# A change to a kernel

A Trainium2 kernel in raw Bass. Each change is traced through the code before it is run; then its result is given, and at the end why.

## The inputs

The reference program's inputs, by name, type and shape:

~~~text
L0_attn_a_hidden_states: float32 [2, 2048, 256]
L0_attn_a_Wq: float32 [256, 256]
L0_attn_a_Wk: float32 [256, 256]
L0_attn_a_Wv: float32 [256, 256]
L0_attn_a_Wc: float32 [256, 256]
L0_attn_a_terrace_mix: float32 [64]
L0_attn_a_index_decays: float32 [16, 64]
L0_attn_a_mega_decays: float32 [16]
L0_attn_b_w_gate: float32 [256, 4]
L0_attn_b_w_q: float32 [256, 128]
L0_attn_b_w_k: float32 [4, 256, 128]
L0_attn_b_w_v: float32 [4, 256, 256]
L0_attn_b_w_gk1: float32 [4, 256, 16]
L0_attn_b_w_gk2: float32 [4, 16, 128]
L0_attn_b_b_gk: float32 [4, 128]
L0_attn_b_w_ks: float32 [256, 128]
L0_attn_b_w_vs: float32 [256, 256]
L0_attn_b_w_gk1s: float32 [256, 16]
L0_attn_b_w_gk2s: float32 [16, 128]
L0_attn_b_b_gks: float32 [128]
L0_attn_b_w_g: float32 [256, 256]
L0_attn_b_w_o: float32 [256, 256]
L0_attn_b_norm_w: float32 [64]
L0_ffn_gate_w: float32 [16, 256]
L0_ffn_w_gate: float32 [16, 256, 128]
L0_ffn_w_up: float32 [16, 256, 128]
L0_ffn_w_down: float32 [16, 128, 256]
L0_ffn_ws_gate: float32 [256, 128]
L0_ffn_ws_up: float32 [256, 128]
L0_ffn_ws_down: float32 [128, 256]
~~~

## The kernel

This version passes the check below. Parts that the changes do not touch are left out, as marked.

~~~python
import numpy as np
import concourse.bass as bass
from concourse import mybir
from contextlib import ExitStack
F32 = mybir.dt.float32
BF16 = mybir.dt.bfloat16
U32 = mybir.dt.uint32
ALU = mybir.AluOpType
ACT = mybir.ActivationFunctionType
AX = mybir.AxisListType
ds = bass.ds
P = 128
B, L, D = 2, 2048, 256
T = B * L
# ... lines 15 to 37 left out
    def sem(self, name):
        self.sems.append(self.nc.alloc_semaphore(self.tag + name))
        return self.sems[-1]
# ... lines 41 to 43 left out
def wait_here(eng, sem, value, passed):
    eng.wait_ge(sem, value)
# ... lines 46 to 53 left out
def phase_project(nc, x, wq, wk, wv, q_parts, k_parts, q_full, k_tok, v_tok):
    with ExitStack() as ctx:
        m = Mem(nc, ctx, "pj_")
        G = 4
        W = G * P
# ... lines 59 to 69 left out
        hT = m.sb("hT", [P, 2, KC, W])
        full = m.sb("full", [P, 2, 4, W])
        part = m.sb("part", [P, 2, 4, 3, W], BF16)
# ... lines 73 to 81 left out
        s_T, s_hT, s_qk, s_full = (m.sem(k) for k in ("T", "hT", "qk", "full"))
# ... lines 83 to 89 left out
        def _(sp):
            for n in range(NS):
                sp.dma_start(x_s[:, n, :, :], x[n * W:(n + 1) * W, :].rearrange("(t p) d -> p t d", p=P)
                             ).then_inc(x_in[n], 16)
                if n == 0:
                    sp.dma_start(wqk_s[:, 1, :, :], wk).then_inc(w_in, 16)
                    sp.dma_start(wqk_s[:, 0, :, :], wq).then_inc(w_in, 16)
                    sp.dma_start(wv_s[:, :, :], wv).then_inc(w_in, 16)
            for n in range(NS):
                b, st, u = n // NSB, n % NSB, n % 2
                for i, j in enumerate(ORDER):
# ... lines 101 to 108 left out
                    sp.dma_start(dst[:, b * D + half:b * D + half + P, st * W:(st + 1) * W].rearrange("s p t -> p s t"),
                                 part[:, u, j, :, :]).then_inc(stored[u], 16)
# ... lines 111 to 122 left out
        def _(pool):
# ... lines 124 to 130 left out
            for n in range(NS):
                u = n % 2
                for j in range(2):
                    pool.wait_ge(s_c0, 4 * n + j + 3)
                    pool.tensor_tensor(rest[:, u, j, :], full[:, u, j, :], part[:, u, j, 0, :], ALU.subtract).then_inc(g_r, 1)
                for j in range(2):
                    pool.wait_ge(s_c1, 4 * n + j + 3)
                    pool.tensor_tensor(part[:, u, j, 2, :], rest[:, u, j, :], part[:, u, j, 1, :], ALU.subtract).then_inc(g_p2, 1)
        @block.vector
        def _(dve):
# ... lines 141 to 157 left out
            for n in range(NS):
# ... lines 159 to 161 left out
                for i, j in ((0, 2), (1, 3)):
                    dve.wait_ge(s_full, 4 * n + i + 1)
                    nc.vector.tensor_copy(part[:, u, j, 0, :], full[:, u, j, :]).then_inc(s_c0, 1)
# ... lines 165 to 168 left out
                for i, j in ((0, 2), (1, 3)):
                    dve.wait_ge(s_r, 2 * n + i + 1)
                    nc.vector.tensor_copy(part[:, u, j, 1, :], rest[:, u, j, :]).then_inc(s_c1, 1)
                for i, j in ((2, 0), (3, 1)):
                    dve.wait_ge(s_full, 4 * n + i + 1)
                    nc.vector.tensor_copy(part[:, u, j, 0, :], full[:, u, j, :]).then_inc(s_c0, 1)
# ... lines 175 to 180 left out
                for i, j in ((2, 0), (3, 1)):
                    dve.wait_ge(g_r, 2 * n + j + 1)
                    nc.vector.tensor_copy(part[:, u, j, 1, :], rest[:, u, j, :]).then_inc(s_c1, 1)
# ... lines 184 to 186 left out
        def _(act):
# ... lines 188 to 199 left out
            def keep_turned(n):
                for k in range(KC):
# ... lines 202 to 204 left out
                    nc.scalar.copy(hT[:, n % 2, k, :], p_T[k][:, :]).then_inc(s_hT, 1)
# ... lines 206 to 294 left out
CH = 1024
# ... lines 296 to 299 left out
def phase_attend(nc, q_parts, k_parts, k_tok, v_tok, terrace_mix, index_decays, mega_decays, Y, kv_dram, x, q_full, wc, kvc,
                 q0, x0, wc_s):
    with ExitStack() as ctx:
        m = Mem(nc, ctx, "at_")
        TW = SEG + P
        KVW = DH * DH + 1
        NHEAD = B * H
        NG = NHEAD * NQ
        PAD = R - 2
        NB = CH // P
        NS_B = 3
# ... lines 311 to 323 left out
        mask = m.sb("mask", [P, 2, 2 * TW], BF16)
# ... lines 325 to 346 left out
        S = [m.ps(f"S{j}", [P, CH]) for j in range(NS_B)]
# ... lines 348 to 354 left out
        s_S, s_mn, s_E = m.sem("S_written"), m.sem("minima"), m.sem("E_done")
# ... lines 356 to 365 left out
        def _(sp):
# ... lines 367 to 370 left out
            def load_qk(n):
                u, slot = n % 2, 0
                for lo, hi in Q_PARTS:
                    for part in range(lo, hi):
                        sp.dma_start(sq[slot * DH:(slot + 1) * DH, u, :],
                                     q_parts[part, n * DH:(n + 1) * DH, :]).then_inc(qk_in[u], 16)
                        slot += 1
                slot = 0
                for part, reps in enumerate(K_REPS):
                    for _ in range(reps):
                        sp.dma_start(sk[slot * DH:(slot + 1) * DH, u, :],
                                     k_parts[part, n * DH:(n + 1) * DH, :]).then_inc(qk_in[u], 16)
# ... lines 383 to 395 left out
            for n in range(NHEAD):
                if n + 2 < NHEAD:
                    sp.wait_ge(s_S, (n + 1) * UH)
# ... lines 399 to 417 left out
        def _(pool):
# ... lines 419 to 436 left out
            pool.memset(mask[:, 1, 0:SEG], MASKED).then_inc(made, 1)
# ... lines 438 to 492 left out
        def _(act):
# ... lines 494 to 514 left out
            def exps(g, k):
                q = g % NQ
                v = unit(g, k)
                s, j, c0, w = units[q][k - 1]
                at = e_at[QUADS[q][s]] + c0
                act.wait_ge(s_mn, v + 1)
                nc.scalar.activation(E[:, at:at + w], S[v % NS_B][:, 0:w], ACT.Exp, bias=mn[:, q, s, 1 + j:2 + j],
                                     scale=-1.0, accum_out=rs[:, q, s, 1 + j:2 + j]).then_inc(s_E, 1)
# ... lines 523 to 525 left out
            def keep_pcs(n):
# ... lines 527 to 529 left out
                nc.scalar.copy(pcs_s[:, :], pcs[:, :]).then_inc(s_pc, 1)
            def keep_pcsT(n):
# ... lines 532 to 534 left out
                nc.scalar.copy(pcsT[:, :], M[:, :]).then_inc(s_pTs, 1)
            def keep_kvr(n):
# ... lines 537 to 539 left out
                nc.scalar.copy(kvr[:, :], M[:, 0:KVW]).then_inc(s_kvr, 1)
# ... lines 541 to 562 left out
        def _(dve):
# ... lines 564 to 570 left out
            def window_minima(g):
                v = unit(g, 0)
                dve.wait_ge(s_S, v + 1)
# ... lines 574 to 577 left out
            def minima(g, k):
# ... lines 579 to 581 left out
                dve.wait_ge(s_S, v + 1)
                nc.vector.tensor_reduce(mn[:, q, s, 1 + j:2 + j], S[v % NS_B][:, 0:w], AX.X, ALU.min).then_inc(s_mn, 1)
# ... lines 584 to 653 left out
        def _(pe):
            pe.wait_ge(made, 10)
            def window(g):
# ... lines 657 to 672 left out
                ins.then_inc(s_S, 1)
            def scores(g, k):
# ... lines 675 to 684 left out
                ins.then_inc(s_S, 1)
# ... lines 686 to 806 left out
def phase_merge(nc, x, q_full, Y, kvc, q0, x0, wc_s, kv_dram, terrace_mix):
    with ExitStack() as ctx:
        m = Mem(nc, ctx, "mg_")
        G = 2
        W = G * P
# ... lines 812 to 827 left out
        s_state, s_lin, s_y, s_T, s_yT, s_zmm, s_z = (m.sem(k) for k in ("state", "lin", "y", "T", "yT", "zmm", "z"))
# ... lines 829 to 872 left out
        def _(act):
            act.wait_ge(cin, 32)
            nc.scalar.activation(tw[:, :], tmix[:, :], ACT.Sigmoid).then_inc(cdone, 1)
            for n in range(NS):
# ... lines 877 to 879 left out
                nc.scalar.copy(yT[:, n % 2, :, :], p_T[n % 2][:, :, :]).then_inc(s_yT, 1)
        @block.vector
        def _(dve):
# ... lines 883 to 885 left out
            def blend(n):
# ... lines 887 to 889 left out
                nc.vector.scalar_tensor_tensor(y[:, n % 2, :], lin[n % 2][:, :], keep[:, 0:1],
                                               Y[:, n * G:(n + 1) * G, :].rearrange("p t d -> p (t d)"), ALU.mult,
                                               ALU.add).then_inc(s_y, 1)
# ... lines 893 to 907 left out
        def _(pe):
            def outputs(n):
# ... lines 910 to 912 left out
                if n >= 2:
                    pe.wait_ge(s_y, n - 1)
# ... lines 915 to 922 left out
            def turn(n):
                if n == 0:
                    pe.wait_ge(made, 5)
                pe.wait_ge(s_y, n + 1)
# ... lines 927 to 951 left out
NE, MH, TOPK = 16, 128, 2
# ... lines 953 to 960 left out
def phase_moe(nc, acc, tw, gate, w_gu, w_down, xs, yb, memory_rows, x_out, tag):
    with ExitStack() as ctx:
# ... lines 963 to 965 left out
        W = G * P
# ... lines 967 to 986 left out
        hT = m.sb("hT", [P, 2, KC, W])
        ex, ex1, sc = m.sb("ex", [P, G, NE]), m.sb("ex1", [P, G, NE]), m.sb("sc", [P, G, NE])
# ... lines 989 to 1000 left out
        before, step_at = m.sb("before", [P, NE]), m.sb("step_at", [P, NE])
# ... lines 1002 to 1015 left out
        bank = [m.ps(f"b{j}", [P, W]) for j in range(8)]
# ... lines 1017 to 1020 left out
        s_T, s_hT, s_log, s_ex, s_chain = (m.sem(k) for k in ("T", "hT", "log", "ex", "chain"))
# ... lines 1022 to 1027 left out
        s_dst, s_xT, s_xTs, s_GU, s_sg, s_hd, s_hT2, s_hTs, s_D, s_y = (
# ... lines 1029 to 1074 left out
        def _(pool):
# ... lines 1076 to 1122 left out
            for t in range(NTILE):
                pool.wait_ge(s_dst, t + 1)
                pool.wait_ge(s_y, t + 1)
# ... lines 1126 to 1130 left out
        def _(act):
# ... lines 1132 to 1144 left out
            for n in range(NS):
                u = n % 2
                for k in range(KC):
# ... lines 1148 to 1150 left out
                    nc.scalar.copy(hT[:, u, k, :], p_T[k][:, :]).then_inc(s_hT, 1)
# ... lines 1152 to 1163 left out
            for t in range(NTILE + 1):
                if t < NTILE:
# ... lines 1166 to 1168 left out
                    nc.scalar.copy(xT[:, t % 2, :, :].rearrange("p k t -> p (k t)"), p_T[t % 2][:, 0:D]).then_inc(s_xTs, 1)
# ... lines 1170 to 1178 left out
        def _(dve):
# ... lines 1180 to 1186 left out
            CH = 10
# ... lines 1188 to 1201 left out
            for n in range(NS):
# ... lines 1203 to 1209 left out
                nc.vector.reciprocal(sc[:, :, :], ex1[:, :, :]).then_inc(s_chain, 1)
                dve.wait_ge(s_chain, n * CH + 2)
                for t in range(G):
                    nc.vector.max(top[:, t, :], sc[:, t, :]).then_inc(s_top, 1)
                dve.wait_ge(s_top, n * (2 * G) + G)
                for t in range(G):
                    nc.vector.max_index(idx[:, t, :], top[:, t, :], sc[:, t, :]).then_inc(s_top, 1)
# ... lines 1217 to 1286 left out
            for t in range(NTILE + 2):
# ... lines 1288 to 1301 left out
                if t >= 2:
# ... lines 1303 to 1306 left out
                    nc.vector.tensor_copy(ysb[:, i % NY, :], p_d[i % 2][:, 0:D]).then_inc(s_y, 1)
# ... lines 1308 to 1317 left out
        def _(pe):
# ... lines 1319 to 1413 left out
            def down(t, at):
                pe.wait_ge(s_hTs, t + 1)
                if t >= 2:
                    pe.wait_ge(s_y, t - 1)
# ... lines 1418 to 1435 left out
NM, MS = 4, 5
GH, GK, GV = 4, 32, 64
# ... lines 1438 to 1440 left out
def phase_route(nc, acc, tw_f, yb, w_gate, gx, hx_dram, hT_dram, tw_dram):
    with ExitStack() as ctx:
# ... lines 1443 to 1445 left out
        W = G * P
# ... lines 1447 to 1460 left out
        hT = m.sb("hT", [P, 2, KC, W])
# ... lines 1462 to 1477 left out
        s_T, s_hT, s_log, s_dist, s_ex, s_chain = (m.sem(k) for k in ("T", "hT", "log", "dist", "ex", "chain"))
# ... lines 1479 to 1511 left out
        def _(pool):
            make_identity(pool, ident, made)
            pool.memset(eps[:, :], LN_EPS).then_inc(made, 1)
            pool.iota(iota_i[:, :], pattern=[[1, NM]], base=0, channel_multiplier=0).then_inc(made, 1)
# ... lines 1516 to 1539 left out
        def _(act):
# ... lines 1541 to 1550 left out
            for n in range(NS):
                u = n % 2
                for k in range(KC):
# ... lines 1554 to 1557 left out
                    nc.scalar.copy(hT[:, u, k, :], p_T[k][:, :]).then_inc(s_hT, 1)
# ... lines 1559 to 1563 left out
        def _(dve):
# ... lines 1565 to 1588 left out
            CH = 12
            stats_of(0)
            scale_of(0)
            for n in range(NS):
# ... lines 1593 to 1621 left out
                nc.vector.tensor_tensor(oh[:, :, :, :].rearrange("p g j e -> p (g j) e"),
                                        iota_m[:, :].unsqueeze(1).to_broadcast([P, G * TOPK, NM]),
                                        idx_f[:, :, :].rearrange("p g j -> p (g j)").unsqueeze(2).to_broadcast(
                                            [P, G * TOPK, NM]), ALU.is_equal).then_inc(s_chain, 1)
# ... lines 1626 to 1658 left out
        def _(pe):
# ... lines 1660 to 1678 left out
            def counts(n):
# ... lines 1680 to 1685 left out
                nc.tensor.matmul(p_c[:, 0:G * NM].rearrange("p (g e) -> p g e", g=G), ones_h[:, :],
                                 run[:, n, :].unsqueeze(1).to_broadcast([P, G, NM]), start=False, stop=False)
                for t in range(1, G):
                    ins = nc.tensor.matmul(p_c[:, 0:t * NM].rearrange("p (g e) -> p g e", e=NM), ones_h[:, :],
                                           sel[:, t:t + 1, :].to_broadcast([P, t, NM]), start=False, stop=(t == G - 1))
# ... lines 1691 to 1695 left out
                if n + 1 < NS:
                    turn(n + 1)
                counts(n)
def phase_gla(nc, gx, hx_dram, w_q, w_k, w_v, w_gk1t, w_gk2, b_gk, yb, o_dram):
    with ExitStack() as ctx:
# ... lines 1701 to 1707 stand in the diff
        BLOCKS = (4, 8, 16, 32, 64)
        BASE, TOP = 0, len(BLOCKS) + 1
        MASKED = (16, 8, 4)
        LEVEL = {s: 1 + i for i, s in enumerate(BLOCKS)}
        FLOOR = -26.0 * GATE_NORM
# ... lines 1713 to 1717 left out
        masks_b = m.sb("masks_b", [P, 4, BK])
        restart = m.sb("restart", [P, UP])
        cvec, cvec_i = m.sb("cvec", [P, U, 1]), m.sb("cvec_i", [P, U, 1], mybir.dt.int32)
        wq, wk = m.sb("wq", [P, KC, P]), m.sb("wk", [P, MS, KC, P])
# ... lines 1722 to 1727 left out
        hT = m.sb("hT", [P, 2, KC, U, P])
# ... lines 1729 to 1735 left out
        V = m.sb("V", [P, 2, U, D])
        A = m.sb("A", [P, 2, GH, 2, P])
        small = m.sb("small", [P, 2, GH, 2, BK])
        kE = m.sb("kE", [P, U, P])
        state = m.sb("state", [P, NSTATE, GV])
        ysb = m.sb("ysb", [P, NY, 2, D])
        bd, hmask = m.sb("bd", [P, 2, 2, GH, GV]), m.sb("hmask", [P, GH, 1])
        S = m.ps("S", [P, GH, 512])
        O = m.ps("O", [P, 512])
# ... lines 1745 to 1760 stand in the diff
        block = ctx.enter_context(nc.Block())
        def shared(a):
            return a % (B + 1) == B
        def mem(a, u):
            return NM if shared(a) else u
        def chain_of(a, u):
            return B * NM + u % B if shared(a) else a % (B + 1) * NM + u
        def sent_before(pair, kind):
            return sum((16 if kind else 32) for q in range(pair % NY, pair, NY) if shared(q // 2) == kind)
        gx_v = gx.rearrange("(b m s p) n -> b s p m n", b=B, m=NM, p=P)
# ... lines 1771 to 1773 left out
        def _(sp):
            for dst_w, src in ((w1t[:, :, :], w_gk1t), (w2[:, :, :], w_gk2), (wq[:, :, :], w_q), (wk[:, :, :, :], w_k),
# ... lines 1776 to 1791 left out
            for i in range(NG):
                if i + NH < NG:
                    load(i + NH)
                if shared(i):
                    for p in range(2):
                        q = 2 * i + p
                        sp.wait_ge(s_y, q + 1)
# ... lines 1799 to 1803 left out
        def _(pool):
# ... lines 1805 to 1807 left out
            pool.iota(cvec_i[:, :, :], pattern=[[1, U], [0, 1]], base=0, channel_multiplier=0).then_inc(made, 1)
# ... lines 1809 to 1813 left out
            pool.memset(A[:, :, :, :, :], 0.0).then_inc(made, 1)
# ... lines 1815 to 1831 left out
            pool.affine_select(out=hmask[:, :, :], in_=hmask[:, :, :], compare_op=ALU.is_ge, fill=0.0, base=0,
                               pattern=[[-GK, GH], [0, 1]], channel_multiplier=1).then_inc(made, 1)
            pool.wait_ge(made, 23)
            pool.affine_select(out=hmask[:, :, :], in_=hmask[:, :, :], compare_op=ALU.is_ge, fill=0.0, base=GK - 1,
                               pattern=[[GK, GH], [0, 1]], channel_multiplier=-1).then_inc(made, 1)
            pool.wait_ge(made, 24)
            def spread(i, p):
                q = 2 * i + p
                if i or p:
                    pool.wait_ge(s_S, 4 * i + 2 * p)
                if q >= 2:
                    pool.wait_ge(s_out, q - 1)
# ... lines 1844 to 1847 left out
                ins.then_inc(s_bd, 1)
            def decays(a):
                z = a % 2
                for i, s in enumerate(BLOCKS):
                    l = 1 + i
                    if i == 0:
                        pool.wait_ge(s_base, 4 * a + 4)
                        if a >= 2:
                            pool.wait_ge(s_kT, a - 1)
                            pool.wait_ge(s_sc, 2 * a - 2)
# ... lines 1858 to 1862 left out
                    far = src.rearrange("p (n h) -> p n h", h=2)[:, :, 1:2]
# ... lines 1864 to 1868 left out
            def send(q):
                a, p = q // 2, q % 2
                if not shared(a):
                    pool.wait_ge(s_y, q + 1)
# ... lines 1873 to 1890 left out
        def _(act):
            act.wait_ge(made, 22)
            act.wait_ge(w_in, 96)
            for e in range(MS):
                act.wait_ge(w12_mm, e + 1)
                nc.scalar.copy(w12[:, e, :, :].rearrange("p k n -> p (k n)"), GB[e % 2][:, 0:KC * P]).then_inc(w12_in, 1)
            def rows_T(a):
                for j in range(2):
# ... lines 1899 to 1901 left out
                    nc.scalar.copy(hT[:, a % 2, :, 2 * j:2 * j + 2, :], GB[1 + j][:, :].rearrange("p (k u t) -> p k u t", k=KC, u=2)
                                   ).then_inc(s_hTe, 1)
            def gates(a):
# ... lines 1905 to 1907 left out
                if shared(a):
                    nc.scalar.activation(zb[:, :], GB[2][:, :], ACT.Identity, bias=bg[:, NM:NM + 1]).then_inc(s_zb, 1)
                else:
                    for u in range(U):
                        ins = nc.scalar.activation(zb[:, u * P:(u + 1) * P], GB[2][:, u * P:(u + 1) * P], ACT.Identity,
                                                   bias=bg[:, u:u + 1])
                    ins.then_inc(s_zb, 1)
                act.wait_ge(s_zb, a + 1)
                nc.scalar.activation(az[:, :], zb[:, :], ACT.Abs).then_inc(s_gate, 1)
                act.wait_ge(s_gate, 3 * a + 1)
# ... lines 1918 to 1924 stand in the diff
                    act.wait_ge(s_Xm, NLV * (a - 1) + 1)
                    act.wait_ge(s_dec, NLV * (a - 1) + 1)
# ... lines 1927 to 1933 stand in the diff
                z = a % 2
                for i in levels:
                    s, l = BLOCKS[i], 1 + i
                    if i == 0:
                        act.wait_ge(s_base, 4 * a + 1)
                        if a >= 2:
                            act.wait_ge(s_out, 2 * a - 2)
# ... lines 1941 to 1945 left out
                    nc.scalar.copy(x1[:, :, 0:s], x0[:, :, 0:s]).then_inc(s_Xc, 1)
            def keep_v(a, j):
                act.wait_ge(s_v, 2 * a + j + 1)
                if j == 0 and a >= 2:
                    act.wait_ge(s_pu, 2 * a - 2)
                nc.scalar.copy(V[:, a % 2, 2 * j:2 * j + 2, :].rearrange("p u n -> p (u n)"), GB[(2, 0)[j]][:, :]
# ... lines 1952 to 1963 stand in the diff
                    act.wait_ge(s_pu, 2 * i)
                nc.scalar.copy(kE[:, :, :].rearrange("p u k -> p (u k)"), O[:, :]).then_inc(s_kE, 1)
            def keep_y(i, p):
                q = 2 * i + p
                act.wait_ge(s_out, q + 1)
                if q >= NY:
                    if shared((q - NY) // 2):
                        act.wait_ge(o_sent[q % NY], sent_before(q, True))
                    else:
                        act.wait_ge(y_sent[q % NY], sent_before(q, False))
# ... lines 1974 to 1980 stand in the diff
            rows_T(1)
            for i in range(NG):
# ... lines 1983 to 1992 stand in the diff
                    keep_v(i + 1, 0)
                    carry(i + 1, (1, 2))
# ... lines 1995 to 2000 stand in the diff
                    rows_T(i + 2)
            keep_y(NG - 1, 1)
        @block.vector
        def _(dve):
            dve.wait_ge(made, 22)
            for x in range(P // BK):
                nc.vector.tensor_copy(masks_b[x * BK:(x + 1) * BK, :, :], masks[x * BK:(x + 1) * BK, :, x * BK:(x + 1) * BK]
                                      ).then_inc(masked, 1)
            dve.wait_ge(masked, P // BK)
# ... lines 2010 to 2015 left out
            def decay_sums(a):
                dve.wait_ge(s_gate, 3 * a + 3)
                nc.vector.scalar_tensor_tensor(g[:, :], zb[:, :], 0.0, ln[:, :], ALU.min, ALU.subtract).then_inc(s_g, 1)
                dve.wait_ge(s_g, a + 1)
                if a:
                    dve.wait_ge(s_ex, 4 * a)
                g4 = g[:, :].rearrange("p (n r) -> p n r", r=4)
                c4 = c[:, :].rearrange("p (n r) -> p n r", r=4)
                d4 = d[:, :].rearrange("p (n r) -> p n r", r=4)
                nc.vector.tensor_tensor_scan(c[:, :], restart[:, :], g[:, :], 0.0, ALU.mult, ALU.add).then_inc(s_c, 1)
                nc.vector.tensor_scalar(d4[:, :, 0], g4[:, :, 1], FLOOR, -1.0, ALU.max, ALU.mult).then_inc(s_d, 1)
                nc.vector.tensor_scalar(d4[:, :, 2], g4[:, :, 2], FLOOR, None, ALU.max).then_inc(s_d, 1)
                dve.wait_ge(s_c, a + 1)
                nc.vector.tensor_tensor(r[:, :].rearrange("p (n r) -> p n r", r=4),
                                        c4[:, :, 3:4].to_broadcast([P, UP // 4, 4]), c4, ALU.subtract).then_inc(s_r, 1)
                dve.wait_ge(s_d, 3 * a + 2)
                nc.vector.scalar_tensor_tensor(d4[:, :, 3], g4[:, :, 3], FLOOR, d4[:, :, 2], ALU.max, ALU.add).then_inc(s_d, 1)
            def base(a):
                z = a % 2
                dve.wait_ge(s_q, a + 1)
                dve.wait_ge(s_ex, 4 * a + 1)
                if a >= 2:
                    dve.wait_ge(s_sc, 2 * a - 2)
                nc.vector.scalar_tensor_tensor(X[:, z, 1, :], GB[0][:, :], QSCALE, eP[:, :], ALU.mult, ALU.mult
                                               ).then_inc(s_base, 1)
                dve.wait_ge(s_ex, 4 * a + 3)
                nc.vector.scalar_tensor_tensor(X[:, z, 0, :], GB[0][:, :], QSCALE, eD[:, :], ALU.mult, ALU.mult
                                               ).then_inc(s_base, 1)
                dve.wait_ge(s_k, a + 1)
                dve.wait_ge(s_ex, 4 * a + 4)
                nc.vector.tensor_tensor(Y[:, z, 0, :], GB[1][:, :], eN[:, :], ALU.mult).then_inc(s_base, 1)
                nc.vector.tensor_tensor(Y[:, z, 1, :], GB[1][:, :], eR[:, :], ALU.mult).then_inc(s_base, 1)
            def carry(a, levels):
                z = a % 2
                for i in levels:
                    s, l = BLOCKS[i], 1 + i
                    if i == 0:
                        dve.wait_ge(s_base, 4 * a + 1)
                        if a >= 2:
                            dve.wait_ge(s_out, 2 * a - 2)
# ... lines 2056 to 2067 left out
            def own(p, s):
                return small[:, p, :, :, :].rearrange("p h v (n r) -> p (h v) n r", r=2 * s)[:, :, :, s:2 * s]
            def place(p, s):
                l, n = MASKED.index(s), BK // (2 * s)
                mask = masks_b[:, l, :].bitcast(U32).rearrange("p (n r) -> p n r", r=2 * s)[:, :, s:2 * s]
                return nc.vector.copy_predicated(own(p, s), mask.unsqueeze(1).to_broadcast([P, GH * 2, n, s]),
                                                 half_at[s].rearrange("p h v (n t) -> p h (v n) t", t=s))
            def masks_of(i, p):
                q = 2 * i + p
                dve.wait_ge(s_sc, q + 1)
                if q >= 2:
                    dve.wait_ge(s_diag, q - 1)
                nc.vector.tensor_tensor(small[:, p, :, :, :], base_at,
                                        masks_b[:, 3, :].unsqueeze(1).unsqueeze(1).to_broadcast([P, GH, 2, BK]),
                                        ALU.mult).then_inc(s_mask, 1)
                for j, s in enumerate((4, 8, 16)):
                    dve.wait_ge(s_mask, 4 * q + j + 1)
# ... lines 2085 to 2091 stand in the diff
                    k = slice(x * BK, (x + 1) * BK)
                    ins = nc.vector.tensor_copy(A[k, p, :, :, k], small[k, p, :, :, :])
                ins.then_inc(s_diag, 1)
            def update(i, p):
                dve.wait_ge(s_pu, 2 * i + p + 1)
                for v in range(2):
                    u = 2 * p + v
                    st = state[:, chain_of(i, u), :]
                    nc.vector.scalar_tensor_tensor(st, st, dec[:, i % 2, DOFF[NLV - 1] + u:DOFF[NLV - 1] + u + 1],
                                                   O[:, u * GV:(u + 1) * GV], ALU.mult, ALU.add).then_inc(s_S, 1)
            targets(0)
            decay_sums(0)
            base(0)
            carry(0, range(NLV))
            for i in range(NG):
                more = i + 1 < NG
                if more:
                    targets(i + 1)
                    decay_sums(i + 1)
                masks_of(i, 0)
                if i:
                    update(i - 1, 1)
                diagonals(i, 0)
                if more:
                    base(i + 1)
                    carry(i + 1, range(NLV))
                masks_of(i, 1)
                update(i, 0)
# ... lines 2120 to 2122 left out
        def _(pe):
            pe.wait_ge(made, 22)
            pe.wait_ge(w_in, 96)
            for e in range(MS):
                if e >= 2:
                    pe.wait_ge(w12_in, e - 1)
                for k in range(KC):
                    ins = nc.tensor.matmul(GB[e % 2][:, k * P:(k + 1) * P], w1t[:, e, k * P:(k + 1) * P], w2[:, e, :],
# ... lines 2131 to 2133 left out
            def two(out, lhs, rhs):
                for k in range(KC):
                    ins = nc.tensor.matmul(out, lhs(k), rhs(k), start=(k == 0), stop=(k == KC - 1))
                return ins
            def rows_T(a):
                pe.wait_ge(ld[a % NH], (a // NH + 1) * 32)
                if a:
                    pe.wait_ge(s_base, 4 * a)
                    pe.wait_ge(s_Ve, 2 * a - 1)
                for j in range(2):
                    for k in range(KC):
                        for v in range(2):
                            ins = nc.tensor.transpose(GB[1 + j][:, (k * 2 + v) * P:(k * 2 + v + 1) * P],
                                                      hx[:, a % NH, 2 * j + v, k * P:(k + 1) * P], ident[:, :])
                    ins.then_inc(s_T, 1)
            def gate(a):
                pe.wait_ge(s_hTe, 2 * a + 2)
                if shared(a):
                    ins = two(GB[2][:, :], lambda k: w12[:, NM, k, :],
                              lambda k: hT[:, a % 2, k, :, :].rearrange("p u t -> p (u t)"))
                else:
                    for u in range(U):
                        ins = two(GB[2][:, u * P:(u + 1) * P], lambda k: w12[:, u, k, :], lambda k: hT[:, a % 2, k, u, :])
                ins.then_inc(s_z, 1)
            def query(a):
                if a:
# ... lines 2160 to 2173 stand in the diff
                else:
                    pe.wait_ge(s_base, 4 * a + 2)
                for v in range(2):
                    u = 2 * j + v
                    ins = two(GB[(2, 0)[j]][:, v * D:(v + 1) * D], lambda k: hT[:, a % 2, k, u, :],
                              lambda k: wv[:, mem(a, u), k, :])
                ins.then_inc(s_v, 1)
            def key_T(i):
                pe.wait_ge(s_Ym, NLV * (i + 1))
                pe.wait_ge(s_Yc, NLV * (i + 1))
                if i:
                    pe.wait_ge(s_S, 4 * i)
                for u in range(U):
                    ins = nc.tensor.transpose(O[:, u * P:(u + 1) * P], Y[:, i % 2, TOP, u * P:(u + 1) * P], ident[:, :])
                ins.then_inc(s_kT, 1)
            def product(i, l, u, h, out, keys, queries):
                r_h = slice(h * GK, (h + 1) * GK)
                return nc.tensor.matmul(out, Y[r_h, i % 2, l, u * P + keys:u * P + keys + out.shape[0]], queries, start=True,
                                        stop=True)
            def at(i, l, u, h, lo, hi):
                return X[h * GK:(h + 1) * GK, i % 2, l, u * P + lo:u * P + hi]
            def carried(i, p, levels):
                if p == 0:
                    for sem in (s_Xm, s_Xc, s_Ym, s_Yc):
                        pe.wait_ge(sem, NLV * i + levels)
            def scores_base(i, p):
                q = 2 * i + p
# ... lines 2201 to 2208 stand in the diff
                            k, u = slice(x * BK, (x + 1) * BK), 2 * p + v
                            product(i, BASE, u, h, base_at[k, h, v, :], x * BK, at(i, BASE, u, h, x * BK, (x + 1) * BK))
            def scores_half(i, p, s):
                l = LEVEL[s]
                carried(i, p, l - 1)
                for v in range(2):
                    for x in range(P // BK):
                        for h in range(GH):
                            k, u = slice(x * BK, (x + 1) * BK), 2 * p + v
                            queries = at(i, l, u, h, x * BK, (x + 1) * BK).rearrange("k (n r) -> k n r", r=2 * s)
                            product(i, l, u, h, half_at[s][k, h, v, :], x * BK, queries[:, :, s:2 * s])
            def scores_far(i, p):
                carried(i, p, 4)
# ... lines 2222 to 2236 stand in the diff
                pe.wait_ge(s_Xm, NLV * (i + 1))
                pe.wait_ge(s_Xc, NLV * (i + 1))
                if p:
                    pe.wait_ge(s_S, 4 * i + 2)
                else:
                    pe.wait_ge(s_kE, i + 1)
                for v in range(2):
                    u = 2 * p + v
                    nc.tensor.matmul(O[:, v * D:(v + 1) * D], X[:, i % 2, TOP, u * P:(u + 1) * P],
                                     bd[:, p, v, :, :].rearrange("p h e -> p (h e)"), start=True, stop=False)
                    for h in range(GH):
                        ins = nc.tensor.matmul(O[:, v * D + h * GV:v * D + (h + 1) * GV], A[:, p, h, v, :],
                                               V[:, i % 2, u, h * GV:(h + 1) * GV], start=False, stop=(h == GH - 1))
                ins.then_inc(s_out, 1)
            def carry_out(i, p):
                pe.wait_ge(s_kE, i + 1)
                pe.wait_ge(s_y, 2 * i + p + 1)
                for v in range(2):
                    u = 2 * p + v
                    for h in range(GH):
                        r_h = slice(h * GK, (h + 1) * GK)
                        ins = nc.tensor.matmul(O[r_h, u * GV:(u + 1) * GV], kE[:, u, r_h],
                                               V[:, i % 2, u, h * GV:(h + 1) * GV], start=True, stop=True)
                ins.then_inc(s_pu, 1)
# ... lines 2261 to 2267 stand in the diff
            for i in range(NG):
                more = i + 1 < NG
                scores_base(i, 0)
                if more:
                    gate(i + 1)
                scores_half(i, 0, 4)
                scores_half(i, 0, 8)
                if more:
                    query(i + 1)
                scores_half(i, 0, 16)
# ... lines 2278 to 2295 stand in the diff
                carry_out(i, 0)
                if i + 2 < NG:
                    rows_T(i + 2)
            output(NG - 1, 1)
            carry_out(NG - 1, 1)
RMS_EPS = 1e-5
def phase_final(nc, acc, hT_dram, o_dram, yb, tw_dram, w_g, w_o, norm_w):
    with ExitStack() as ctx:
        m = Mem(nc, ctx, "fn_")
        G = 4
        W = G * P
# ... lines 2307 to 2313 left out
        hT = m.sb("hT", [P, 2, KC, W])
# ... lines 2315 to 2322 left out
        s_g, s_silu, s_gate, s_mix, s_chain, s_sq, s_rms, s_y = (
            m.sem(k) for k in ("g", "silu", "gate", "mix", "chain", "sq", "rms", "y"))
        s_T, s_yT, s_zmm, s_z = (m.sem(k) for k in ("T", "yT", "zmm", "z"))
        CH = 3
        block = ctx.enter_context(nc.Block())
        @block.sync
        def _(sp):
            def load(n):
# ... lines 2331 to 2333 left out
                sp.dma_start(hT[:, u, :, :], hT_dram[:, :, n * W:(n + 1) * W].rearrange("k p t -> p k t")).then_inc(h_in[u], 16)
                if n >= 2:
                    sp.wait_ge(s_y, n - 1)
# ... lines 2337 to 2349 left out
        def _(pool):
# ... lines 2351 to 2353 left out
            for n in range(NS):
                pool.wait_ge(s_silu, n + 1)
                if n >= 2:
                    pool.wait_ge(s_y, n - 1)
# ... lines 2358 to 2362 left out
        def _(act):
# ... lines 2364 to 2370 left out
            for n in range(NS):
                act.wait_ge(s_mix, (n + 1) * G * TOPK)
                if n:
                    act.wait_ge(s_chain, (n - 1) * CH + 1)
                    act.wait_ge(s_y, n)
# ... lines 2376 to 2380 left out
                for k in range(KC):
# ... lines 2382 to 2384 left out
                    nc.scalar.copy(yT[:, k, :], p_T[:, k, :]).then_inc(s_yT, 1)
        @block.vector
        def _(dve):
# ... lines 2388 to 2399 left out
            def norm(n):
# ... lines 2401 to 2408 left out
                nc.vector.tensor_tensor(sq[:, :].rearrange("p (n e) -> p n e", e=GV),
                                        of.rearrange("p (n e) -> p n e", e=GV),
                                        inv[:, :].unsqueeze(2).to_broadcast([P, G * GH, GV]), ALU.mult).then_inc(s_chain, 1)
# ... lines 2412 to 2415 left out
                nc.vector.tensor_tensor(y[:, :], sq[:, :], gate[:, u, :], ALU.mult).then_inc(s_y, 1)
# ... lines 2417 to 2429 left out
        def _(pe):
# ... lines 2431 to 2443 left out
            for n in range(NS):
                if n + 1 < NS:
                    gates(n + 1)
                pe.wait_ge(s_y, n + 1)
# ... lines 2448 to 2491 left out
def kernel(**inputs):
# ... lines 2493 to 2498 left out
    def part(prefix):
        return {k[len(prefix):]: np.asarray(v) for k, v in inputs.items() if k.startswith(prefix)}
# ... lines 2501 to 2536 left out
~~~

## The check

Each version is built for the chip and then run in the instruction-level simulator with its race detector on. The run must end, and the outputs must be finite and agree with the reference within bounds. A version can fail by a data race, a semaphore race, a deadlock, NaN or inf, wrong values, a read of memory that it has not written, or a refusal by the build. The simulator fills memory that was never written with NaN and refuses most reads of bytes that still belong to an earlier tile.

## Change 1, to the kernel above

~~~diff
--- before.py
+++ after.py
@@ -1701,7 +1701,8 @@
         m = Mem(nc, ctx, "gl_")
         U = 4
         UP = U * P
-        BK = 32
+        BK = 64
+        BH = BK // 2
         NCHUNK = CAP // P
         NG = NCHUNK * (B + 1)
         NSTATE = B * NM + B
@@ -1745,16 +1746,16 @@
         GB = [m.ps(f"GB{j}", [P, 512]) for j in range(3)]
         def part(lo, width):
             return S[:, :, lo:lo + 2 * width].rearrange("p h (v t) -> p h v t", v=2)
-        far_at, cross_at, base_at = part(0, 2 * BK), part(128, BK), part(288, BK)
-        half_at = {16: part(192, 16), 8: part(224, 16), 4: part(256, 16)}
+        base_at, cross_at, far_at = part(0, BK), part(320, BH), part(384, BK)
+        half_at = {16: part(128, BH), 8: part(192, BH), 4: part(256, BH)}
         made, w_in, masked, w12_mm, w12_in = (m.sem(k) for k in ("made", "w_in", "masked", "w12_mm", "w12_in"))
         ld = [m.sem(f"ld{u}") for u in range(NH)]
         s_T, s_hTe, s_kT, s_kE, s_z, s_q, s_k, s_v, s_Ve = (
             m.sem(k) for k in ("T", "hTe", "kT", "kE", "z", "q", "k", "v", "Ve"))
         s_zb, s_gate, s_g, s_c, s_r, s_d, s_ex = (m.sem(k) for k in ("zb", "gate", "g", "c", "r", "d", "ex"))
         s_base, s_Xm, s_Xc, s_Ym, s_Yc, s_dec = (m.sem(k) for k in ("base", "Xm", "Xc", "Ym", "Yc", "dec"))
-        s_sc, s_mask, s_diag, s_Ae, s_out, s_y, s_pu, s_S, s_bd = (
-            m.sem(k) for k in ("sc", "mask", "diag", "Ae", "out", "y", "pu", "S", "bd"))
+        s_sc, s_mask, s_diag, s_far, s_cross, s_out, s_y, s_pu, s_S, s_bd = (
+            m.sem(k) for k in ("sc", "mask", "diag", "far", "cross", "out", "y", "pu", "S", "bd"))
         s_flag, s_dst = m.sem("flag"), m.sem("dst")
         y_sent, o_sent = ([m.sem(f"{k}{u}") for u in range(NY)] for k in ("y_sent", "o_sent"))
         NLV = len(BLOCKS)
@@ -1918,7 +1919,7 @@
                 nc.scalar.activation(az[:, :], az[:, :], ACT.Exp, scale=-1.0).then_inc(s_gate, 1)
                 act.wait_ge(s_gate, 3 * a + 2)
                 nc.scalar.activation(ln[:, :], az[:, :], ACT.Ln, bias=1.0).then_inc(s_gate, 1)
-            def exps(a):
+            def exps_whole(a):
                 act.wait_ge(s_c, a + 1)
                 if a:
                     act.wait_ge(s_Ym, NLV * (a - 1) + 1)
@@ -1927,7 +1928,10 @@
                 nc.scalar.activation(eP[:, :], c[:, :], ACT.Exp, scale=1.0 / GATE_NORM).then_inc(s_ex, 1)
                 act.wait_ge(s_r, a + 1)
                 nc.scalar.activation(eR[:, :], r[:, :], ACT.Exp, scale=1.0 / GATE_NORM).then_inc(s_ex, 1)
+            def exps_inner(a):
                 act.wait_ge(s_d, 3 * a + 3)
+                if a:
+                    act.wait_ge(s_base, 4 * a)
                 nc.scalar.activation(eD[:, :], d[:, :], ACT.Exp, scale=1.0 / GATE_NORM).then_inc(s_ex, 1)
                 nc.scalar.activation(eN[:, :], d[:, :], ACT.Exp, scale=-1.0 / GATE_NORM).then_inc(s_ex, 1)
             def carry(a, levels):
@@ -1952,12 +1956,17 @@
                                ).then_inc(s_Ve, 1)
             def keep_far(i, p):
                 q = 2 * i + p
-                act.wait_ge(s_mask, 4 * q + 4)
+                act.wait_ge(s_sc, q + 1)
                 if q >= 2:
                     act.wait_ge(s_out, q - 1)
-                nc.scalar.copy(A[0:64, p, :, :, 64:P], far_at[0:64, :, :, :])
-                nc.scalar.copy(A[0:BK, p, :, :, BK:2 * BK], cross_at[0:BK, :, :, :])
-                nc.scalar.copy(A[64:96, p, :, :, 96:P], far_at[64:96, :, :, BK:2 * BK]).then_inc(s_Ae, 1)
+                nc.scalar.copy(A[0:BK, p, :, :, BK:P], far_at[0:BK, :, :, :]).then_inc(s_far, 1)
+            def keep_cross(i, p):
+                q = 2 * i + p
+                act.wait_ge(s_mask, 4 * q + 4)
+                for x in range(P // BK):
+                    k = slice(x * BK, x * BK + BH)
+                    ins = nc.scalar.copy(small[k, p, :, :, BH:BK], cross_at[k, :, :, :])
+                ins.then_inc(s_cross, 1)
             def keep_kE(i):
                 act.wait_ge(s_kT, i + 1)
                 if i:
@@ -1974,7 +1983,8 @@
                 nc.scalar.copy(ysb[:, q % NY, :, :].rearrange("p v n -> p (v n)"), O[:, :]).then_inc(s_y, 1)
             rows_T(0)
             gates(0)
-            exps(0)
+            exps_whole(0)
+            exps_inner(0)
             carry(0, range(NLV))
             keep_v(0, 0)
             keep_v(0, 1)
@@ -1983,10 +1993,14 @@
                 more = i + 1 < NG
                 if more:
                     gates(i + 1)
-                    exps(i + 1)
                 if i:
                     keep_y(i - 1, 1)
                 keep_far(i, 0)
+                if more:
+                    exps_whole(i + 1)
+                keep_cross(i, 0)
+                if more:
+                    exps_inner(i + 1)
                 keep_kE(i)
                 if more:
                     carry(i + 1, (0,))
@@ -1995,6 +2009,7 @@
                     carry(i + 1, (3, 4))
                 keep_y(i, 0)
                 keep_far(i, 1)
+                keep_cross(i, 1)
                 if more:
                     keep_v(i + 1, 1)
                 if i + 2 < NG:
@@ -2085,7 +2100,7 @@
                     place(p, s).then_inc(s_mask, 1)
             def diagonals(i, p):
                 q = 2 * i + p
-                dve.wait_ge(s_mask, 4 * q + 4)
+                dve.wait_ge(s_cross, q + 1)
                 if q >= 2:
                     dve.wait_ge(s_out, q - 1)
                 for x in range(P // BK):
@@ -2160,14 +2175,15 @@
                     pe.wait_ge(s_Ve, 2 * a)
                 two(GB[0][:, :], lambda k: wq[:, k, :], lambda k: hT[:, a % 2, k, :, :].rearrange("p u t -> p (u t)")
                     ).then_inc(s_q, 1)
-            def key(a):
+            def key(a, j):
                 if shared(a):
-                    ins = two(GB[1][:, :], lambda k: wk[:, NM, k, :],
-                              lambda k: hT[:, a % 2, k, :, :].rearrange("p u t -> p (u t)"))
+                    ins = two(GB[1][:, 2 * j * P:2 * (j + 1) * P], lambda k: wk[:, NM, k, :],
+                              lambda k: hT[:, a % 2, k, 2 * j:2 * j + 2, :].rearrange("p u t -> p (u t)"))
                 else:
-                    for u in range(U):
+                    for u in range(2 * j, 2 * j + 2):
                         ins = two(GB[1][:, u * P:(u + 1) * P], lambda k: wk[:, u, k, :], lambda k: hT[:, a % 2, k, u, :])
-                ins.then_inc(s_k, 1)
+                if j:
+                    ins.then_inc(s_k, 1)
             def value(a, j):
                 if j == 0:
                     pe.wait_ge(s_zb, a + 1)
@@ -2201,8 +2217,8 @@
                 if p == 0:
                     pe.wait_ge(s_base, 4 * i + 4)
                 if q:
-                    pe.wait_ge(s_mask, 4 * q)
-                    pe.wait_ge(s_Ae, q)
+                    pe.wait_ge(s_far, q)
+                    pe.wait_ge(s_cross, q)
                 for v in range(2):
                     for x in range(P // BK):
                         for h in range(GH):
@@ -2222,15 +2238,15 @@
                 for v in range(2):
                     u = 2 * p + v
                     for h in range(GH):
-                        product(i, LEVEL[64], u, h, far_at[0:64, h, v, :], 0, at(i, LEVEL[64], u, h, 64, P))
-                    for h in range(GH):
-                        product(i, LEVEL[32], u, h, far_at[64:96, h, v, BK:2 * BK], 64, at(i, LEVEL[32], u, h, 96, P))
-                    for h in range(GH):
-                        ins = product(i, LEVEL[32], u, h, cross_at[0:BK, h, v, :], 0, at(i, LEVEL[32], u, h, BK, 2 * BK))
+                        product(i, LEVEL[64], u, h, far_at[0:BK, h, v, :], 0, at(i, LEVEL[64], u, h, BK, P))
+                    for x in range(P // BK):
+                        for h in range(GH):
+                            ins = product(i, LEVEL[32], u, h, cross_at[x * BK:x * BK + BH, h, v, :], x * BK,
+                                          at(i, LEVEL[32], u, h, x * BK + BH, (x + 1) * BK))
                 ins.then_inc(s_sc, 1)
             def output(i, p):
                 q = 2 * i + p
-                pe.wait_ge(s_Ae, q + 1)
+                pe.wait_ge(s_far, q + 1)
                 pe.wait_ge(s_diag, q + 1)
                 pe.wait_ge(s_bd, q + 1)
                 pe.wait_ge(s_Ve, 2 * i + 2)
@@ -2261,7 +2277,8 @@
             rows_T(0)
             gate(0)
             query(0)
-            key(0)
+            key(0, 0)
+            key(0, 1)
             value(0, 0)
             value(0, 1)
             rows_T(1)
@@ -2278,18 +2295,20 @@
                 if i:
                     output(i - 1, 1)
                 scores_far(i, 0)
+                if more:
+                    key(i + 1, 0)
                 if i:
                     carry_out(i - 1, 1)
                 if more:
-                    key(i + 1)
+                    key(i + 1, 1)
                 key_T(i)
                 scores_base(i, 1)
+                if more:
+                    value(i + 1, 0)
                 scores_half(i, 1, 4)
                 scores_half(i, 1, 8)
-                if more:
-                    value(i + 1, 0)
+                output(i, 0)
                 scores_half(i, 1, 16)
-                output(i, 0)
                 scores_far(i, 1)
                 if more:
                     value(i + 1, 1)
~~~

### Trace

1. The diff, in order.
 - `BK` goes from 32 to 64 and `BH = 32` is new. This changes `masks_b`, `small` and every `P // BK` loop (4 trips to 2).
 - The regions of `S` (one PSUM bank per head) are laid out again.
 - `s_Ae` becomes `s_far` and `s_cross`.
 - `exps` splits into `exps_whole` and `exps_inner`, the latter with a new wait on `s_base`.
 - `keep_far` waits on `s_sc` in place of `s_mask` and does one copy. `keep_cross` is new and writes `small`.
 - ACT's main order changes.
 - `diagonals` waits on `s_cross`.
 - `key` is issued in two halves into `GB[1]`.
 - `scores_base`, `scores_far` and `output` change waits or shapes.
 - In PE's loop, `value(i+1, 0)` and `output(i, 0)` move up.

2. Does the layout of `S` overlap? `part(lo, w)` takes 2w columns. base is 0–128, half 16 is 128–192, half 8 is 192–256, half 4 is 256–320, cross is 320–384 and far is 384–512. These are disjoint and end exactly at 512 fp32, one 2 KiB bank per head.

3. Do the shapes agree? In `scores_half`, `queries[:, :, s:2 * s]` has 64/(2s)·s = 32 columns, matching `BH`. In `place`, n is 8, 4, 2 for s = 4, 8, 16. `half_at` regroups v (stride 32) with n (stride s), and n·s = 32, so the merge is regular. Outputs start at partitions 0 or 64 with 64 or 32 rows. Head h uses row group h and bank h, so different row groups do not share a bank. The shapes hold.

4. Is A completely covered? `diagonals` writes two 64×64 blocks, `keep_far` writes rows 0–63 by columns 64–127, and the lower left keeps `pool.memset(A..., 0.0)`. Within a block, `small` gets the base product times the mask, then s = 4, 8, 16, then cross at key rows 0–31 and query columns 32–63. The builder of `masks` is left out. The slice `masks[x * BK:..., :, x * BK:...]` shows a mask over all P columns; its contents cannot be checked.

5. `keep_cross` writes `small[k, p, :, :, BH:BK]` after `act.wait_ge(s_mask, 4 * q + 4)`, which follows all four DVE writes. DVE reads it after `dve.wait_ge(s_cross, q + 1)`. Its next write of that slot is program-ordered behind `dve.wait_ge(s_diag, q - 1)`. That handoff is ordered.

6. Can `scores_base` overwrite `S` too early? For q = 1 it waits `s_far >= 1` and `s_cross >= 1`. The latter implies `s_mask >= 4`, so DVE and both ACT readers have finished. The dropped `s_mask` wait is covered.

7. What did `keep_far` lose? Before, `act.wait_ge(s_mask, 4 * q + 4)` held ACT until DVE had finished reading `S` for q. The old copies from `far_at` and `cross_at` into A used nothing DVE had produced, and the old regions were disjoint, so between ACT and DVE that wait only kept the engines apart. Now `act.wait_ge(s_sc, q + 1)` stands there, and DVE's `masks_of` begins with the same `dve.wait_ge(s_sc, q + 1)`.

8. Does something else order the two? Take i = 0, p = 0. ACT has `gates(1)`, then `keep_far(0, 0)`. DVE has `decay_sums(1)`, which waits `s_gate >= 6` from `gates(1)`, then `masks_of(0, 0)`. Both engines reach `s_sc >= 1`, and one increment by the last matmul of `scores_far(0, 0)` releases both.
 ACT then reads `far_at[0:BK]`: banks h = 0..3, columns 384–511, partitions 0–63. DVE reads `base_at` on all partitions: the same four banks, columns 0–127. `place` goes on with columns 128–319. The first ACT wait on DVE's masks is in `keep_cross`, after the copy. DVE waits for no `s_far`. Nothing orders the pair.

9. Is that harmless because both only read and the columns differ? The Trainium skill's PSUM page says no: two engines in one bank and quadrant at once raise `PSUM_COLLISION`, a ScalarE read with a VectorE read included, disjoint columns included, and the readers mostly get wrong data. Quadrants 0 and 1 are shared here. At p = 1 the same happens: ACT's `keep_far(i, 1)` and DVE's `masks_of(i, 1)` both wait for `s_sc >= 2i + 2`. At q ≥ 2, `s_out >= q - 1` concerns an older A slot and separates nothing.

10. Other handoffs of banks stay exclusive. `key(i+1, 0)` and `key(i+1, 1)` fill disjoint columns of `GB[1]`; no PE work between them touches that bank, and `s_k` rises only after j = 1, before `base` reads. `value(i+1, 0)` still waits on `s_zb` for `GB[2]`. `output(i, 0)` still waits on `s_kE` before it writes O.

11. Is there a deadlock? PE's `output(i, 0)` needs `s_far` and `s_diag` of 2i+1. `s_diag` needs `s_cross`, which needs `exps_whole(i+1)` and DVE's masks. `exps_whole(i+1)` needs `decay_sums(i+1)`, which DVE issues before `masks_of(i, 0)`. DVE's `update(i-1, 1)` needs `carry_out(i-1, 1)`, which PE issues before `key_T(i)`. `base(i+1)` needs `key(i+1, 1)` and `exps_inner(i+1)`; the latter's own waits are for `s_d` and `s_base >= 4(i+1)`, from `base(i)`, and on ACT it stands behind `keep_cross(i, 0)`, which needs DVE's masks. No cycle appears. DVE's final lines in the loop (2120–2122) are left out.

12. Do eD and eN get overwritten too soon? `exps_inner` for a = 1 waits `s_base >= 4`, the last of `base(0)`. That closes it. `small` and `masks_b` together grow by 2,560 bytes per partition; the total cannot be formed from the printed lines.

13. The forecast: the one fault found is the unordered ACT and DVE access to the `S` banks, released by the same increment at the very first q. It should be reported as a PSUM bank conflict. The doubt is whether the detector counts read against read; if it does not, the printed lines otherwise hold together and the version would pass.

Verdict before the run: it fails with a data race (chance of passing: 36 in 100).

### Result

The version failed with a data race.

~~~text
PsumBankConflict: PSUM bank conflict (core 0): DVE READ(gl_S) and the earlier Activation READ(gl_S) both use PSUM bank 0, partitions 0-31, and nothing orders them: the earlier instruction is Activation instruction #1925 and engine DVE is only synchronized with Activation instructions through #1924.
Prior Instruction I-30550 : ACT TensorCopy wait:S[gl_sc]>=1 out=[dt.float32@gl_A_set+64:[[2048, 64], [128, 8], [1, 64]]] in=[dt.float32@gl_S_set+384:[[2048, 64], [512, 4], [1, 128]]]  update:S[gl_far]++1
Current Instruction I-32176 : DVE TensorTensor wait:S[gl_sc]>=1 out=[dt.float32@gl_small_set:[[1024, 128], [1, 512]]] in=[dt.float32@gl_S_set:[[2048, 128], [512, 4], [1, 128]], dt.float32@gl_masks_b_set+192:[[256, 128], [0, 4], [0, 2], [1, 64]]] op=AluOpType.mult  update:S[gl_mask]++1
~~~

## Trying a fix

Step 8 found this fault: ACT's `keep_far` copy, instruction #1925, reads `gl_S` from +384 while DVE's masking product reads it from 0, both released by `gl_sc` >= 1. DVE must wait for `s_far`; restoring ACT's mask wait would undo the early far copy.

~~~diff
--- before.py
+++ after.py
@@ -2091,4 +2091,5 @@
                 q = 2 * i + p
                 dve.wait_ge(s_sc, q + 1)
+                dve.wait_ge(s_far, q + 1)
                 if q >= 2:
                     dve.wait_ge(s_diag, q - 1)
~~~

`keep_far` raises `s_far` on completion, so every DVE read of `S` now follows it; `keep_cross` already follows DVE through `s_mask`. The new risk is a cycle: `masks_of` now waits behind ACT's `keep_y`, and `update` behind that. The printed PE order supplies `output` first, and `diagonals` already depended on the same ACT work. Pool's left-out order and the unseen masks remain the main doubts. Chance of passing: 80 in 100.

The patched version passed the check.

The run confirms the cure in the simulator; the patched version was not run on a chip. `keep_far` still waits for no mask and still precedes `exps_whole`, so the change's early copy stays. Given up is the overlap of that copy with DVE's masking product, and `masks_of` now also waits behind ACT's `keep_y`. The kept `s_sc` wait is redundant, since `s_far` implies it. Pool's order stays unprinted, but this run ended without deadlock.

## Why change 1 failed

Two engines may not access one PSUM bank and quadrant at once, reads included: the Trainium skill's PSUM page, which measured ScalarE reads against VectorE reads, found mostly wrong data. On a chip the data read would be at risk when the reads overlap; this kernel was not run on one. Before the change, `act.wait_ge(s_mask, 4 * q + 4)` in `keep_far` put ACT's copies behind DVE's four mask instructions of that q.

The trace in hindsight. The forecast was right, and by the reported cause: steps 7 to 9 decided it. The 2,560 bytes of step 12 recount to 2,048 for `small` plus 512 for `masks_b`. The doubt in step 13, whether the detector counts a read against a read, is settled: it does. Step 4 rested on the left-out contents of `masks`, and step 11 left open DVE's lines at the loop's end. The failing run stopped at the conflict and tested neither; the patched version, with one more wait, ran to its end with values within bounds, so on the simulator neither doubt hid a second fault.

To carry over. When a wait that kept two engines apart in one PSUM bank and quadrant is dropped or replaced, find another chain of waits that orders their accesses, whatever releases each of them, even if both only read and their columns are disjoint.
